# A change to a kernel

A Trainium2 kernel in raw Bass. Each change is traced through the code before it is run; then its result is given, and at the end why.

## The inputs

From the reference program:

~~~python
kernel_name = 'mk_flamingo_gated_d4_seqx_r8_5ed4c8'
~~~

The reference program's inputs, by name, type and shape:

~~~text
x: float32 [16, 128, 256]
ctx_2048: float32 [16, 128, 256]
g_xattn: float32 [4]
g_ffn: float32 [4]
L0_xattn_time_decay: float32 [256]
L0_xattn_time_first: float32 [256]
L0_ffn_input2: float32 [256, 256]
L0_ffn_scale: float32 []
L0_ffn_scale1: float32 []
L1_xattn_Wh: float32 [2, 128, 128]
L1_xattn_wg_w: float32 [256, 256]
L1_xattn_wo_w: float32 [256, 256]
L1_xattn_gn_gamma: float32 [256]
L1_xattn_gn_beta: float32 [256]
L1_ffn_gate_w: float32 [256, 32]
L1_ffn_wg: float32 [32, 256, 96]
L1_ffn_wu: float32 [32, 256, 96]
L1_ffn_wd: float32 [32, 96, 256]
L1_ffn_sg: float32 [256, 192]
L1_ffn_su: float32 [256, 192]
L1_ffn_sd: float32 [192, 256]
L2_ffn_gate_w: float32 [704, 256]
L2_ffn_up_w: float32 [704, 256]
L2_ffn_down_w: float32 [256, 704]
L2_ffn_gate_s: float32 [704]
L2_ffn_up_s: float32 [704]
L2_ffn_down_s: float32 [256]
L3_ffn_gate_w: float32 [1024, 256]
L3_ffn_gate_b: float32 [1024]
L3_ffn_val_w: float32 [1024, 256]
L3_ffn_val_b: float32 [1024]
L3_ffn_out_w: float32 [256, 1024]
L3_ffn_out_b: float32 [256]
~~~

## The kernel

This version passes the check below. Parts that the changes do not touch are left out, as marked.

~~~python
from contextlib import ExitStack
import concourse.bass as bass
from concourse import mybir
B, T, C = 16, 128, 256
P = 128
CH = C // P
GB = 4
NG = B // GB
W = GB * T
EPS = 1e-5
GN_EPS = 1e-3
F32 = mybir.dt.float32
# ... lines 13 to 19 left out
    def __init__(self, eng, sem, base=0, guard=None):
        self.eng, self.sem, self.base, self.guard, self.n = eng, sem, base, guard, 0
# ... lines 22 to 57 left out
    def sem(self, name):
        s = self.ctx.enter_context(self.nc.semaphore(f"{self.name}_{name}"))
        self.sems.append(s.num)
        return s
    def sb(self, name, shape, dt=F32):
        return self.ctx.enter_context(self.nc.sbuf_tensor(f"{self.name}_{name}", shape, dt))
# ... lines 64 to 67 left out
    def __init__(self, ph, stats, eps, scale=1.0):
        self.stats, self.eps, self.scale = stats, eps, scale
# ... lines 70 to 72 left out
        self.chain = ph.sem("norm_chain")
# ... lines 74 to 87 left out
        for _ in range(3):
# ... lines 89 to 101 left out
def load_phase(nc, ctx, a, g):
    ph = Phase(nc, ctx, "load")
    loaded = ph.sem("loaded")
# ... lines 105 to 124 left out
def wkv_phase(nc, ctx, a, g):
    ph = Phase(nc, ctx, "wkv")
# ... lines 127 to 137 left out
    sb = ph.sb("sb", [P, 2, CH, W])
    y = ph.sb("y", [P, 2, CH, W])
    psk = [ph.ps(f"k{i}", [P, CH, W]) for i in range(2)]
    psy = [ph.ps(f"y{i}", [P, GB, C]) for i in range(2)]
# ... lines 142 to 153 left out
    x_done = ph.sem("x_done")
    chain = ph.sem("chain")
# ... lines 156 to 249 left out
def fp8_phase(nc, ctx, a, g):
    ph = Phase(nc, ctx, "fp8")
# ... lines 252 to 255 left out
    scales = ph.sb("scales", [P, 2])
# ... lines 257 to 263 left out
    psy = [ph.ps(f"y{i}", [P, GB, C]) for i in range(2)]
    w_loaded = ph.sem("w_loaded")
    setup = ph.sem("setup")
    chain = ph.sem("chain")
# ... lines 268 to 272 left out
    x_done = ph.sem("x_done")
# ... lines 274 to 279 left out
    with nc.Block() as block:
# ... lines 281 to 285 left out
        def _(dve):
# ... lines 287 to 295 left out
            with dve.Fori(0, NG // 2) as j:
# ... lines 297 to 302 left out
                for k in range(2):
                    dve.wait_ge(y_ready, 2 * j + k + 1)
                    for i in range(GB):
# ... lines 306 to 308 left out
                        nc.vector.bn_stats(g.stats[:, b], g.x[:, b]).then_inc(x_done, 1)
            dve.wait_ge(x_done, B)
        @block.scalar
        def _(act):
            with act.Fori(0, NG // 2) as j:
                for k in range(2):
                    act.wait_ge(qt_made, 2 * j + k + 1)
                    nc.scalar.copy(qt[:, k], psq[k][:]).then_inc(qt_ready, 1)
# ... lines 317 to 334 left out
RH = 2
def retention_scores_phase(nc, ctx, a, g):
    ph = Phase(nc, ctx, "scores")
    norm = Norm(ph, g.stats, EPS)
    wh = ph.sb("wh", [P, RH, P])
# ... lines 340 to 343 left out
    xt = ph.sb("xt", [P, CH, W])
# ... lines 345 to 365 left out
    chain = ph.sem("chain")
    c_dram = a["ctx_t"].rearrange("h p (n w) -> n p h w", w=W)
    with nc.Block() as block:
        @block.sync
        def _(sp):
            sp.dma_start(wh[:], a["ret_wh"]).then_inc(w_loaded, 16)
# ... lines 372 to 398 left out
        def _(act):
            with act.Fori(0, NG) as n:
                act.wait_ge(xt_made, n + 1)
                nc.scalar.copy(xt[:], ps_a[:]).then_inc(xt_ready, 1)
                act.wait_ge(q_made, n + 1)
                nc.scalar.copy(qt[:], ps_b[:]).then_inc(q_ready, 1)
# ... lines 405 to 409 left out
        def _(pe):
            pe.wait_ge(w_loaded, 48)
            def group(j, k, first, last):
# ... lines 413 to 432 left out
                wide = ps_c[:].rearrange("p a b -> p (a b)")
# ... lines 434 to 445 left out
                wide = ps_b[:].rearrange("p a b -> p (a b)")
# ... lines 447 to 455 left out
def retention_out_phase(nc, ctx, a, g):
    ph = Phase(nc, ctx, "ret")
# ... lines 458 to 475 left out
    x_done = ph.sem("x_done")
    chain = ph.sem("chain")
# ... lines 478 to 480 left out
    with nc.Block() as block:
# ... lines 482 to 487 left out
        def _(act):
            with act.Fori(0, NG // 2) as j:
                for k in range(2):
                    act.wait_ge(o_made, 2 * j + k + 1)
                    dst = o[:, bass.ds((2 * j + k) * GB, GB)].rearrange("p b (h c) -> p h b c", h=RH)
                    nc.scalar.copy(dst, pso[k][:]).then_inc(o_ready, 1)
            with act.Fori(0, NG // 2) as j:
                for k in range(2):
                    act.wait_ge(yt_made, 2 * j + k + 1)
                    nc.scalar.copy(yt[:, k], pso[k][:].rearrange("p h b c -> p h (b c)")).then_inc(yt_ready, 1)
        @block.vector
        def _(dve):
# ... lines 500 to 506 left out
            with dve.Fori(0, NG // 2) as j:
                step = Steps(dve, chain, per * j)
                for k in range(2):
# ... lines 510 to 513 left out
                    step(nc.vector.tensor_tensor(yn[:, k], yn[:, k], over_batches(beta), ALU.add))
                    nc.vector.tensor_tensor(yn[:, k], yn[:, k], g.w[:, bass.ds(n * GB, GB)], ALU.mult).then_inc(
                        y_ready, 1)
                for k in range(2):
                    n = 2 * j + k
                    dve.wait_ge(z_ready, n + 1)
                    for i in range(GB):
                        b = n * GB + i
                        step(nc.vector.scalar_tensor_tensor(g.x[:, b], psz[k][:, i], g.gates[:, 1:2], g.x[:, b],
                                                            ALU.mult, ALU.add))
                        nc.vector.bn_stats(g.stats[:, b], g.x[:, b]).then_inc(x_done, 1)
            dve.wait_ge(x_done, B)
        @block.tensor
        def _(pe):
            for n in range(NG):
                if n >= 2:
                    pe.wait_ge(o_ready, n - 1)
                for h in range(RH):
                    ins = nc.tensor.matmul(pso[n % 2][:, h], g.at[:, h], g.v[:, n * GB:(n + 1) * GB, h * P:(h + 1) * P],
# ... lines 533 to 536 left out
            with pe.Fori(0, NG // 2) as j:
# ... lines 538 to 552 left out
def retention_phase(nc, ctx, a, g):
    ph = Phase(nc, ctx, "keep")
    g.v = ph.sb("v", [P, B, C])
    g.w = ph.sb("w", [P, B, C])
    g.at = ph.sb("at", [P, RH, T])
# ... lines 558 to 562 left out
NE, TOP, FE, FS = 32, 6, 96, 192
CR = 2 * (NE + 1)
PADS = 8
def split_norm(nc, ctx, a, g, name, router):
    ph = Phase(nc, ctx, name)
    norm = Norm(ph, g.stats, EPS)
    xn = ph.sb("xn", [P, 2, GB, C])
    xt = ph.sb("xt", [P, 2, CH, W])
    psx = [ph.ps(f"x{i}", [P, CH, W]) for i in range(2)]
# ... lines 572 to 574 left out
    high_ready = ph.sem("high_ready")
    low_ready = ph.sem("low_ready")
    if router:
# ... lines 578 to 584 left out
        parts = ph.sb("parts", [P, 2, GB, CR])
        psl = [ph.ps(f"l{i}", [P, GB, NE]) for i in range(2)]
        psc = [ph.ps(f"c{i}", [P, W]) for i in range(2)]
# ... lines 588 to 595 left out
        chain = ph.sem("chain")
        per = 2 * (GB + 3 + 1 + GB + 4 + 1)
    with nc.Block() as block:
# ... lines 599 to 603 left out
        def _(dve):
            norm.on_vector(nc, dve)
            if router:
# ... lines 607 to 610 left out
                nc.vector.memset(parts[:, :, :, CR - 1:CR], 0.0).then_inc(pads_ready, 1)
                dve.wait_ge(pads_ready, 4)
            with dve.Fori(0, NG // 2) as j:
# ... lines 614 to 617 left out
                if router:
                    step = Steps(dve, chain, per * j)
                    for k in range(2):
                        dve.wait_ge(scores_ready, 2 * j + k + 1)
                        for i in range(GB):
                            dve.sem_inc(passed, 1)
                            step(nc.vector.max(top[:, i], scores[:, k, i, 0:NE]))
                        step(nc.vector.tensor_reduce(total[:], top[:, :, 0:TOP], AX.X, ALU.add))
                        step(nc.vector.tensor_scalar(total[:], total[:], 1e-20, None, ALU.add))
                        step(nc.vector.reciprocal(total[:], total[:]))
                        step(nc.vector.tensor_copy(top[:, :, TOP:8], scores[:, k, :, NE:NE + 2]))
                        for i in range(GB):
                            dve.sem_inc(passed, 1)
# ... lines 631 to 634 left out
                        step(nc.vector.tensor_tensor(comb[:], comb[:], total[:].to_broadcast([P, GB, NE]), ALU.mult))
                        step(nc.vector.tensor_copy(comb_high[:], comb[:]))
                        step(nc.vector.tensor_copy(parts[:, k, :, 0:NE], comb_high[:]))
                        nc.vector.tensor_tensor(parts[:, k, :, NE + 1:2 * NE + 1], comb[:], comb_high[:],
                                                ALU.subtract).then_inc(parts_ready, 1)
        @block.scalar
        def _(act):
            with act.Fori(0, NG // 2) as j:
                for k in range(2):
                    n = 2 * j + k
                    act.wait_ge(xt_made, n + 1)
                    nc.scalar.copy(xt[:, k], psx[k][:]).then_inc(xt_ready, 1)
                    act.wait_ge(xt_ready, n + 1)
                    nc.scalar.copy(g.xh[:, :, bass.ds(n * W, W)], xt[:, k]).then_inc(high_ready, 1)
                if router:
# ... lines 650 to 653 left out
                    for k in range(2):
                        n = 2 * j + k
                        act.wait_ge(comb_made, n + 1)
                        nc.scalar.copy(g.cbt[:, bass.ds(n * W, W)], psc[k][0:CR, :]).then_inc(comb_ready, 1)
            act.wait_ge(high_ready, NG)
            if router:
                act.wait_ge(comb_ready, NG)
        @block.gpsimd
        def _(pool):
            with pool.Fori(0, NG // 2) as j:
                for k in range(2):
                    n = 2 * j + k
                    pool.wait_ge(high_ready, n + 1)
                    for h in range(CH):
                        nc.gpsimd.tensor_tensor(g.xl[:, h, bass.ds(n * W, W)], xt[:, k, h],
                                                g.xh[:, h, bass.ds(n * W, W)], ALU.subtract).then_inc(low_ready, 1)
            pool.wait_ge(low_ready, CH * NG)
        @block.tensor
        def _(pe):
            if router:
                pe.wait_ge(w_loaded, 16)
            with pe.Fori(0, NG // 2) as j:
                for k in range(2):
                    for i in range(GB):
                        pe.wait_ge(xn_ready, (2 * j + k) * GB + i + 1)
                        for h in range(CH):
                            ins = nc.tensor.transpose(psx[k][:, h, i * T:(i + 1) * T],
                                                      xn[:, k, i, h * P:(h + 1) * P], g.ident[:])
                    ins.then_inc(xt_made, 1)
                if router:
                    for k in range(2):
                        pe.wait_ge(xt_ready, 2 * j + k + 1)
                        for i in range(GB):
                            for h in range(CH):
                                ins = nc.tensor.matmul(psl[k][:, i], xt[:, k, h, i * T:(i + 1) * T], gate_w[:, h],
                                                       start=(h == 0), stop=(h == CH - 1))
                        ins.then_inc(logits_ready, 1)
                    for k in range(2):
                        pe.wait_ge(parts_ready, 2 * j + k + 1)
                        for i in range(GB):
                            ins = nc.tensor.transpose(psc[k][0:CR, i * T:(i + 1) * T], parts[:, k, i], g.ident[:])
# ... lines 695 to 718 stand in the diff
    hid_ready = ph.sem("hid_ready")
    hid_h_ready = ph.sem("hid_h_ready")
    hid_l_ready = ph.sem("hid_l_ready")
    down_done = ph.sem("down_done")
# ... lines 723 to 734 stand in the diff
        down = ph.sb("down", [P, C])
        scaled = ph.sb("scaled", [P, GB, C])
# ... lines 737 to 823 stand in the diff
                            u = starts[grp] + t
# ... lines 825 to 892 stand in the diff
    g.xl = ph.sb("xl", [P, CH, TOK], F32R)
    g.cbt = ph.sb("cbt", [CR, TOK], F32R)
    with ExitStack() as inner:
        split_norm(nc, inner, a, g, "router", True)
    with ExitStack() as inner:
        gated_ffn(nc, inner, a, g, "moe", [6, 6, 6, 4, 4], "moe_w", 5, combine="moe_sel")
def swiglu_phase(nc, ctx, a, g):
    ph = Phase(nc, ctx, "swi")
    g.xh = ph.sb("xh", [P, CH, TOK], F32R)
    g.xl = ph.sb("xl", [P, CH, TOK], F32R)
    with ExitStack() as inner:
        split_norm(nc, inner, a, g, "swi_norm", False)
    with ExitStack() as inner:
        gated_ffn(nc, inner, a, g, "ffn", [6], "swi_w", 6, scales=("swi_unit", "swi_down"))
HT = 8
BLK = 32
NBLK = P // BLK
NGRP = T // BLK
MAXROW = 3 * HT
SB = C // BLK
VC = (NBLK + 1) * 2 * HT
NS = 2 * NGRP
ON_VECTOR = (3, 7)
def channel_attention_phase(nc, ctx, a, g):
    ph = Phase(nc, ctx, "ca")
    norm = Norm(ph, g.stats, EPS)
    rstd_s = ph.sb("rstd_s", [P, B])
    sel_raw = ph.sb("sel_raw", [P, 2, NGRP, P])
    sel = ph.sb("sel", [P, 2, NGRP, P], F32R)
    spread = ph.sb("spread", [P, 2, C], F32R)
    pick = ph.sb("pick", [P, 2])
    kin = ph.sb("kin", [P, 2, NGRP, C])
    khi = ph.sb("khi", [P, NGRP, C], F32R)
    kst = ph.sb("kst", [P, 2, NGRP, C], F32R)
    kbd = [ph.sb(f"kbd{i}", [P, NGRP, NBLK, C], F32R) for i in range(2)]
    vin = ph.sb("vin", [P, 2, HT, SB * NGRP])
    vparts = ph.sb("vparts", [P, 2, 2, HT, SB * NGRP], F32R)
    vbd = [ph.sb(f"vbd{i}", [P, NBLK + 1, 2, HT, SB * NGRP], F32R) for i in range(2)]
# ... lines 931 to 942 left out
    at = ph.sb("at", [P, 2 * NGRP, NBLK, HT])
# ... lines 944 to 955 left out
    chain = ph.sem("chain")
# ... lines 957 to 970 left out
    high_ready = ph.sem("high_ready")
    low_ready = {True: ph.sem("low_by_vector"), False: ph.sem("low_by_pool")}
# ... lines 973 to 977 left out
    x_done = ph.sem("x_done")
# ... lines 979 to 982 left out
    def wait_low(eng, b, n):
        if n < 0:
            b, n = b - 1, n + NS
        if within(b):
            mine = n in ON_VECTOR
            same = [t for t in range(NS) if (t in ON_VECTOR) == mine]
            eng.wait_ge(low_ready[mine], len(same) * b + same.index(n) + 1)
    def take_low(eng, engine, b, n):
        mine = n in ON_VECTOR
        eng.wait_ge(high_ready, NS * b + n + 1)
        wait(eng, av_done, NS * b + n + 1 - BUFS)
        engine.tensor_tensor(prob_l[:, n % BUFS], prob[:, n % BUFS], prob_h[:, n % BUFS],
                             ALU.subtract).then_inc(low_ready[mine], 1)
    with nc.Block() as block:
        @block.sync
        def _(sp):
            sp.dma_start(sel_raw[:], a["ca_sel"]).then_inc(const_loaded, 16)
# ... lines 1000 to 1003 left out
            def body(b, k):
                other = (k + 1) % 2
                if within(b + 3):
                    wait(sp, kst_ready, b + 2)
                    sp.sem_inc(passed, 1)
                    wait(sp, vparts_ready, b + 2)
                    sp.sem_inc(passed, 1)
                    load(b + 3, other)
                def block_k(pair):
                    sp.wait_ge(kst_ready, b + 3)
                    sp.sem_inc(passed, 1)
                    wait(sp, s_made, NS * b + 4 * pair + 4)
                    sp.sem_inc(passed, 1)
                    for m in range(NBLK):
                        rows, grps = slice(BLK * m, BLK * (m + 1)), slice(2 * pair, 2 * pair + 2)
                        sp.dma_start(kbd[k][rows, grps, m].bitcast(F32), kst[rows, k, grps].bitcast(F32)).then_inc(kbd_ready[k][pair], 16)
                if within(b + 2):
                    block_k(0)
                if within(b + 1):
                    sp.wait_ge(vparts_ready, b + 2)
                    wait(sp, av_done, NS * (b - 1) + NS)
                    for m in range(NBLK):
                        rows = slice(BLK * m, BLK * (m + 1))
                        sp.dma_start(vbd[other][rows, m].bitcast(F32), vparts[rows, other].bitcast(F32)).then_inc(vbd_ready[other], 16)
                if within(b + 2):
                    block_k(1)
            body(-3, 1)
            sp.wait_ge(zeros_ready, 2 * (2 + NBLK))
            pipeline(sp, -2, B, B, 1, 3, body)
        @block.gpsimd
        def _(pool):
# ... lines 1035 to 1041 left out
            def body(b, k):
                for n in range(NS):
                    if within(b) and n not in ON_VECTOR:
                        take_low(pool, nc.gpsimd, b, n)
                    if n == 0 and within(b + 2):
                        pool.wait_ge(k_loaded[k], 16 * (b + 2 - k) + 32)
                        wait(pool, kst_ready, b + 2)
                        pool.sem_inc(passed, 1)
                        nc.gpsimd.tensor_scalar(khi[:], kin[:, k], pick[:, 1:2], 1.0, ALU.mult, ALU.mult).then_inc(
                            khi_ready, 1)
                    if n == 1 and within(b + 2):
                        if not isinstance(b, int) or b >= 0:
                            pool.wait_ge(vbd_ready[k], 32 * (b - k) + 64)
                        pool.sem_inc(passed, 1)
                        nc.gpsimd.tensor_scalar(vparts[:, k, 0], vin[:, k], 1.0, 0.0, ALU.mult, ALU.add).then_inc(
                            pool_chain, 1)
                        pool.wait_ge(pool_chain, b + 3)
                        nc.gpsimd.tensor_tensor(vparts[:, k, 1], vin[:, k], vparts[:, k, 0], ALU.subtract).then_inc(
                            vparts_ready, 1)
            pipeline(pool, -2, B, B, 1, 2, body)
        @block.vector
        def _(dve):
# ... lines 1064 to 1067 left out
            step(nc.vector.tensor_copy(sel[:], sel_raw[:]))
# ... lines 1069 to 1072 left out
            nc.vector.engine_nop().then_inc(const_ready, 1)
            def body(b, k):
                step = Steps(dve, chain, NDVE * (b + 2))
# ... lines 1076 to 1082 left out
                def add_max(batch, i, pair):
                    dve.wait_ge(rows_made, 2 * batch + pair + 1)
                    grps = slice(2 * pair, 2 * pair + 2)
                    nc.vector.tensor_tensor(qs_max[i][:, grps].rearrange("p g c -> p (g c)"), psq[:, pair],
                                            qs[i][:, grps].rearrange("p g c -> p (g c)"),
                                            ALU.add).then_inc(qm_ready, 1)
                def stack_k():
# ... lines 1090 to 1093 left out
                    nc.vector.scalar_tensor_tensor(kst[:, k], kin[:, k], pick[:, 0:1], khi[:], ALU.mult,
                                                   ALU.add).then_inc(kst_ready, 1)
                def make_q():
# ... lines 1097 to 1101 left out
                    nc.vector.tensor_tensor(ql[:], q[:], qh[:], ALU.subtract).then_inc(q_ready, 1)
# ... lines 1103 to 1111 left out
                def residual():
                    n = b - 2
                    dve.wait_ge(xt_made, b - 1)
                    nc.vector.scalar_tensor_tensor(g.x[:, n], psq[:, 1, 0:C], g.gates[:, 2:3], g.x[:, n], ALU.mult,
                                                   ALU.add).then_inc(x_done, 1)
# ... lines 1117 to 1137 left out
                if step.n < NDVE:
                    dve.sem_inc(chain, NDVE - step.n)
            pipeline(dve, -2, B + 1, B, 2, 2, body)
            dve.wait_ge(x_done, B)
            row_stats(nc, dve, g, stats_done)
        @block.scalar
        def _(act):
            def body(b, k):
                def evacuate(pair):
                    act.wait_ge(av_done, NS * (b - 1) + 4 * pair + 4)
                    if not isinstance(b, int) or b >= 2:
                        act.wait_ge(ot_made, b - 1)
                    nc.scalar.copy(osb[:, 2 * pair:2 * pair + 2], pso[0:VC, 2 * pair:2 * pair + 2]).then_inc(
                        o_ready, 1)
                for n in range(NS):
                    if within(b):
                        act.wait_ge(s_made, NS * b + n + 1)
                        wait_low(act, b, n - BUFS)
                        nc.scalar.activation(prob[:, n % BUFS], pss[:], ACT.Exp).then_inc(prob_ready, 1)
                    if n == 5 and within(b + 2):
                        act.wait_ge(qs_made, b + 3)
                        nc.scalar.copy(qs[k][:].rearrange("p g c -> p (g c)"),
                                       psq[:].rearrange("p a b -> p (a b)")).then_inc(qs_ready, 1)
                    if within(b):
                        act.wait_ge(prob_ready, NS * b + n + 1)
                        wait(act, av_done, NS * b + n + 1 - BUFS)
                        nc.scalar.copy(prob_h[:, n % BUFS], prob[:, n % BUFS]).then_inc(high_ready, 1)
                    if n in (0, 2) and within(b - 1):
                        evacuate(n // 2)
            pipeline(act, -2, B, B, 2, 2, body)
        @block.tensor
        def _(pe):
            pe.wait_ge(const_ready, 1)
            def body(b, k):
                other = (k + 1) % 2
                def stack_q():
                    pe.wait_ge(q_ready, b + 3)
                    wait(pe, qm_ready, 2 * (b + 1) + 1)
                    wait(pe, x_done, b - 1)
                    for grp in range(NGRP):
                        dst = psq[:, grp // 2, (grp % 2) * C:(grp % 2 + 1) * C]
# ... lines 1179 to 1181 left out
                def max_rows(batch, pair):
                    pe.wait_ge(max_done, NS * batch + 4 * pair + 4)
                    for grp in (2 * pair, 2 * pair + 1):
                        dst = psq[:, pair, (grp % 2) * C:(grp % 2 + 1) * C]
# ... lines 1186 to 1227 left out
                def transpose_sums():
# ... lines 1229 to 1231 left out
                    wait(pe, x_done, b - 1)
                    pe.sem_inc(passed, 1)
# ... lines 1234 to 1244 left out
                for n in range(NS):
# ... lines 1246 to 1251 left out
                    if n == 6 and within(b + 1):
                        if within(b + 2):
                            pe.wait_ge(qs_ready, b + 3)
                        wait(pe, x_done, b - 1)
# ... lines 1256 to 1271 left out
HH = P // HC
QH = HH // 2
NQ = HEADS // QH
def causal_attention_phase(nc, ctx, a, g):
    ph = Phase(nc, ctx, "causal")
# ... lines 1277 to 1320 left out
    x_done = ph.sem("x_done")
    chain = ph.sem("chain")
    NDVE = 2
    with nc.Block() as block:
        @block.sync
        def _(sp):
# ... lines 1327 to 1329 left out
            def body(b, k):
                wait(sp, kz_steps, HH * (b - 1))
                sp.sem_inc(passed, 1)
                wait(sp, vz_steps, CH * (b - 1))
                sp.sem_inc(passed, 1)
                sp.dma_start(kin[:, k], k_dram[b]).then_inc(kv_loaded[k], 16)
                sp.dma_start(vin[:, k], a["ctx"][b]).then_inc(kv_loaded[k], 16)
            pipeline(sp, 0, B - 1, B, 2, 0, body)
        @block.gpsimd
        def _(pool):
            pool.wait_ge(const_loaded, 32)
            pool.wait_ge(const_ready, 1)
            def body(b, k):
                other = (k + 1) % 2
                if within(b + 1):
                    wait(pool, av_done, NQ * b)
                    pool.sem_inc(passed, 1)
                    for h in range(CH):
                        cols = vz[other][:, h * HH:(h + 1) * HH].rearrange("p i c -> p (i c)")
                        diag = bass.AP(cols.tensor, cols.offset, [list(cols.ap[0]), [P + HC, HH], [1, HC]])
                        nc.gpsimd.tensor_scalar(
                            diag, vin[:, other, h * P:(h + 1) * P].rearrange("p (i c) -> p i c", c=HC), 1.0, 0.0,
                            ALU.mult, ALU.add).then_inc(vz_steps, 1)
                if within(b + 2):
                    pool.wait_ge(kv_loaded[k], 16 * (b + 2 - k) + 32)
                    wait(pool, s_made, CH * (b + 1))
                    pool.sem_inc(passed, 1)
                    for i in range(HH):
                        nc.gpsimd.tensor_scalar(kz[k][:, :, i], kin[:, k], hmask[:, i:i + 1], 1.0, ALU.mult,
                                                ALU.mult).then_inc(kz_steps, 1)
            pipeline(pool, -2, B, B, 1, 2, body)
        @block.vector
        def _(dve):
# ... lines 1363 to 1370 left out
            def body(b, k):
# ... lines 1372 to 1411 left out
        def _(act):
            def body(b, k):
                other = (k + 1) % 2
                def exponential(h):
                    n = CH * (b + 1) + h
                    act.wait_ge(s_ready, n + 1)
                    wait(act, pt_made, NQ * (b - 1) + 2 * h + 2)
                    wait(act, total_done, CH * (b - 1) + h + 1)
                    nc.scalar.activation(prob[other][:, h * HH:(h + 1) * HH], s[:, h], ACT.Exp).then_inc(prob_ready, 1)
                def transposed(u):
                    act.wait_ge(pt_made, NQ * b + u + 1)
                    wait(act, av_done, NQ * (b - 1) + u + 1)
                    nc.scalar.copy(pt[:, u * QH:(u + 1) * QH], psp[u % 2][:]).then_inc(pt_ready, 1)
                if within(b - 1):
                    act.wait_ge(av_done, NQ * b)
                    wait(act, xt_made, b - 1)
                    nc.scalar.copy(ot[:], pso[:]).then_inc(ot_ready, 1)
                for h in range(CH):
                    if within(b):
                        transposed(2 * h)
                        transposed(2 * h + 1)
                    if h == 1 and within(b + 2):
                        act.wait_ge(qt_made, b + 3)
                        nc.scalar.copy(qt[k][:], psq[:].rearrange("p (h t) -> p h t", t=T)).then_inc(qt_ready, 1)
                    if within(b + 1):
                        exponential(h)
            pipeline(act, -2, B, B, 2, 2, body)
        @block.tensor
        def _(pe):
            pe.wait_ge(const_ready, 1)
            def body(b, k):
                other = (k + 1) % 2
                def scores(h):
# ... lines 1445 to 1448 left out
                    for m in range(2):
                        dst = pss[h][:, 4 * m:4 * m + 4]
# ... lines 1451 to 1496 left out
HID = 4 * C
HB = HID // P
MAGIC_ROUND = 1.5 * 2.0 ** 23
def bit_phase(nc, ctx, a, g):
    ph = Phase(nc, ctx, "bit")
    norm = Norm(ph, g.stats, EPS)
    names = ("bit_gate_w", "bit_val_w", "bit_out_w")
    wide = CH * HID
# ... lines 1505 to 1521 left out
    hid = ph.sb("hid", [P, 2, HID])
# ... lines 1523 to 1538 left out
    chain = ph.sem("chain")
# ... lines 1540 to 1554 left out
    hid_ready = ph.sem("hid_ready")
    NDVE = 15
    with nc.Block() as block:
# ... lines 1558 to 1575 left out
        def _(dve):
# ... lines 1577 to 1592 left out
            def quantise(step, src, tmp, dst, n, k):
                m, inv, scale = (sx[:, k, 4 * n + i:4 * n + i + 1] for i in range(3))
# ... lines 1595 to 1600 left out
            def body(b, k):
# ... lines 1602 to 1628 left out
        def _(act):
            def body(b, k):
                other = (k + 1) % 2
                if within(b):
                    act.wait_ge(gv_made, b + 1)
                    act.wait_ge(sx_ready, b + 1)
                    wait(act, hid_ready, b - 1)
                    nc.scalar.activation(val[:, k], ps_v[:], ACT.Copy, scale=sx[:, k, 3:4]).then_inc(val_ready, 1)
                    act.wait_ge(pre_ready, b + 1)
                    nc.scalar.activation(act_g[:, k], pre[:, k], ACT.Silu).then_inc(silu_ready, 1)
                if within(b - 1):
                    act.wait_ge(ht_made, b)
                    wait(act, y_made, b - 2)
                    nc.scalar.copy(qht[:, other], ps_t[:]).then_inc(ht_ready, 1)
                if within(b + 2):
                    act.wait_ge(qt_made, b + 3)
                    wait(act, gv_made, b + 1)
                    nc.scalar.copy(qxt[:, k], ps_q[:]).then_inc(qt_ready, 1)
            pipeline(act, -2, B, B, 3, 2, body)
        @block.gpsimd
        def _(pool):
            pool.wait_ge(b_loaded, 48)
            def body(b, k):
                pool.wait_ge(val_ready, b + 1)
                nc.gpsimd.tensor_tensor(val[:, k], val[:, k], bias[1][:], ALU.add).then_inc(biased, 1)
                pool.wait_ge(silu_ready, b + 1)
                pool.wait_ge(biased, b + 1)
                wait(pool, h_ready, b - 1)
                nc.gpsimd.tensor_tensor(hid[:, k], act_g[:, k], val[:, k], ALU.mult).then_inc(hid_ready, 1)
            pipeline(pool, 0, B - 1, B, 2, 0, body)
        @block.tensor
        def _(pe):
# ... lines 1661 to 1667 left out
            def body(b, k):
                other = (k + 1) % 2
                if within(b + 1):
# ... lines 1671 to 1673 left out
                    for dst, w in ((ps_g, gate_w), (ps_v, val_w)):
                        for m in range(2):
                            cols = slice(m * HID // 2, (m + 1) * HID // 2)
# ... lines 1677 to 1701 left out
    ph = Phase(nc, ctx, "store")
# ... lines 1703 to 1721 left out
        g.gates = whole.sb("gates", [P, 8])
# ... lines 1723 to 1727 left out
def lay_out(x, ctx_2048, g_xattn, g_ffn, **w):
# ... lines 1729 to 1749 left out
    idx = np.arange(T)
# ... lines 1751 to 1755 left out
    def gated(gate, up, down, tiles):
        out = np.zeros((tiles, P, 3 * C), np.float32)
        for n, m in enumerate((gate, up)):
            wide = np.zeros((C, tiles * P), np.float32)
# ... lines 1760 to 1768 left out
    tiles = -(-units // P)
# ... lines 1770 to 1777 left out
    tiles = -(-inter // P)
    a["swi_w"] = gated(np.asarray(w["L2_ffn_gate_w"]).T, np.asarray(w["L2_ffn_up_w"]).T,
                       np.asarray(w["L2_ffn_down_w"]).T, tiles)
    unit = np.zeros((2, tiles * P), np.float32)
# ... lines 1782 to 1792 left out
    sel = np.zeros((P, 2, NGRP, NBLK, BLK // HT, HT), np.float32)
    for grp in range(NGRP):
# ... lines 1795 to 1799 left out
    part = np.arange(P) % BLK // HT
# ... lines 1801 to 1824 left out
~~~

## The check

Each version is built for the chip and then run in the instruction-level simulator with its race detector on. The run must end, and the outputs must be finite and agree with the reference within bounds. A version can fail by a data race, a semaphore race, a deadlock, NaN or inf, wrong values, a read of memory that it has not written, or a refusal by the build. The simulator fills memory that was never written with NaN and refuses most reads of bytes that still belong to an earlier tile.

## Change 1, to the kernel above

~~~diff
--- before.py
+++ after.py
@@ -695,24 +695,26 @@
                         ins.then_inc(comb_made, 1)
                 pe.wait_ge(low_ready, 2 * CH * j + 2 * CH)
 def gated_ffn(nc, ctx, a, g, name, groups, weights, gate, combine=None, scales=None):
+    assert all(n % 2 == 0 for n in groups) and sorted(groups, reverse=True) == list(groups)
     ph = Phase(nc, ctx, name)
     most = max(groups)
+    tiles = sum(groups)
     raw = ph.sb("raw", [P, most, 3 * C])
     high = [ph.sb(f"high{i}", [P, most, 3 * C], F32R) for i in range(min(2, len(groups)))]
     low = [ph.sb(f"low{i}", [P, most, 3 * C], F32R) for i in range(min(2, len(groups)))]
     silu = ph.sb("silu", [P, 2, W])
     prod = ph.sb("prod", [P, 2, W])
     hid = ph.sb("hid", [P, 2, W])
-    hid_h = ph.sb("hid_h", [P, 3, W], F32R)
-    hid_l = ph.sb("hid_l", [P, 3, W], F32R)
+    hid_h = ph.sb("hid_h", [P, 2, W], F32R)
+    hid_l = ph.sb("hid_l", [P, 2, W], F32R)
     psg = [ph.ps(f"g{i}", [P, W]) for i in range(2)]
     psu = [ph.ps(f"u{i}", [P, W]) for i in range(2)]
     psy = ph.ps("y", [P, GB * C])
     loaded = ph.sem("loaded")
     small_loaded = ph.sem("small_loaded")
+    small_ready = ph.sem("small_ready")
     high_ready = ph.sem("high_ready")
     low_ready = ph.sem("low_ready")
-    small_ready = ph.sem("small_ready")
     gu_made = ph.sem("gu_made")
     silu_ready = ph.sem("silu_ready")
     prod_ready = ph.sem("prod_ready")
@@ -723,12 +725,10 @@
     x_done = ph.sem("x_done")
     stats_done = ph.sem("stats_done")
     chain = ph.sem("chain")
-    tiles = sum(groups)
     if combine:
-        sel_raw = ph.sb("sel_raw", [CR, most * P])
+        sel_raw = ph.sb("sel_raw", [CR, tiles * P])
         sel = ph.sb("sel", [CR, tiles * P], F32R)
         psc = [ph.ps(f"c{i}", [P, W]) for i in range(2)]
-        sel_chain = ph.sem("sel_chain")
     if scales:
         unit = ph.sb("unit", [P, 2, tiles])
         down_in = ph.sb("down_in", [P, C])
@@ -737,87 +737,111 @@
     CHUNKS = TOK // W
     starts = [sum(groups[:i]) for i in range(len(groups))]
     counts = [CHUNKS * s for s in starts]
+    pieces = [0] + [groups[0] + (CHUNKS - 1) * sum(groups[1:i]) for i in range(1, len(groups))]
+    SMALLS = 2 if scales else 1
+    AHEAD = 2
+    def done(idx):
+        return AHEAD + idx + 1
     with nc.Block() as block:
         @block.sync
         def _(sp):
-            if scales:
-                sp.dma_start(unit[:], a[scales[0]]).then_inc(small_loaded, 16)
-                sp.dma_start(down_in[:], a[scales[1]]).then_inc(small_loaded, 16)
             for grp, n in enumerate(groups):
-                if combine:
-                    if grp:
-                        sp.wait_ge(small_ready, grp)
-                    sp.dma_start(sel_raw[:, 0:n * P], a[combine][:, starts[grp] * P:(starts[grp] + n) * P]).then_inc(
-                        small_loaded, 16)
                 if grp:
-                    sp.wait_ge(low_ready, grp)
-                sp.dma_start(raw[:, 0:n], a[weights][starts[grp]:starts[grp] + n].rearrange("n p w -> p n w")).then_inc(
-                    loaded, 16)
-        def split_high(act, grp):
-            n = groups[grp]
-            act.wait_ge(loaded, 16 * (grp + 1))
-            if grp >= 2:
-                act.wait_ge(down_done, 1 + counts[grp - 1])
-            nc.scalar.copy(high[grp % 2][:, 0:n], raw[:, 0:n]).then_inc(high_ready, 1)
-        def split_low(pool, grp):
-            n = groups[grp]
-            pool.wait_ge(high_ready, grp + 1)
-            if grp >= 2:
-                pool.wait_ge(down_done, 1 + counts[grp - 1])
-            nc.gpsimd.tensor_tensor(low[grp % 2][:, 0:n], raw[:, 0:n], high[grp % 2][:, 0:n], ALU.subtract).then_inc(
-                low_ready, 1)
+                    sp.wait_ge(low_ready, pieces[grp])
+                for t in range(n) if grp == 0 else [None]:
+                    part = slice(0, n) if t is None else slice(t, t + 1)
+                    src = a[weights][starts[grp] + part.start:starts[grp] + part.stop]
+                    sp.dma_start(raw[:, part], src.rearrange("n p w -> p n w")).then_inc(loaded, 16)
+                if grp == 0 and combine:
+                    sp.dma_start(sel_raw[:], a[combine]).then_inc(small_loaded, 16)
+                if grp == 0 and scales:
+                    sp.dma_start(unit[:], a[scales[0]]).then_inc(small_loaded, 16)
+                    sp.dma_start(down_in[:], a[scales[1]]).then_inc(small_loaded, 16)
+        def piece(grp, c, t):
+            cols = bass.ds((c - 1) * C, C)
+            n = groups[grp + 1]
+            into = (grp + 1) % 2
+            return [x[:, t, cols] for x in (raw, high[into], low[into])], pieces[grp + 1] + (c - 1) * n + t
+        def over_chunks(eng, grp, body, peel):
+            if peel == 0:
+                body(0)
+            with eng.Fori(1 if peel == 0 else 0, CHUNKS if peel == 0 else CHUNKS - 1) as c:
+                body(c)
+            if peel:
+                body(CHUNKS - 1)
         @block.scalar
         def _(act):
-            split_high(act, 0)
+            for t in range(groups[0]):
+                act.wait_ge(loaded, 16 * (t + 1))
+                nc.scalar.copy(high[0][:, t], raw[:, t]).then_inc(high_ready, 1)
             for grp, n in enumerate(groups):
-                if grp + 1 < len(groups):
-                    split_high(act, grp + 1)
-                with act.Fori(0, CHUNKS) as c:
+                def body(c):
                     for t in range(n):
                         idx = counts[grp] + n * c + t
                         act.wait_ge(gu_made, idx + 1)
-                        act.wait_ge(prod_ready, 1 + idx - 1 if t >= 2 else 1 + counts[grp] + n * c)
-                        kw = {"scale": unit[:, 0, starts[grp] + t:starts[grp] + t + 1]} if scales else {}
+                        act.wait_ge(prod_ready, done(idx - 2))
+                        u = starts[grp] + t
+                        kw = {"scale": unit[:, 0, u:u + 1]} if scales else {}
                         nc.scalar.activation(silu[:, t % 2], psg[t % 2][:], ACT.Silu, **kw).then_inc(silu_ready, 1)
-                        act.wait_ge(hid_ready, idx + 1)
-                        act.wait_ge(down_done, 1 + idx - 2 if t >= 3 else 1 + counts[grp] + n * c)
-                        nc.scalar.copy(hid_h[:, t % 3], hid[:, t % 2]).then_inc(hid_h_ready, 1)
+                        if grp + 1 < len(groups) and not isinstance(c, int) and t < groups[grp + 1]:
+                            (src, dst, _), before = piece(grp, c, t)
+                            act.wait_ge(loaded, 16 * (groups[0] + grp + 1))
+                            act.wait_ge(down_done, done(counts[grp] - 1))
+                            nc.scalar.copy(dst, src).then_inc(high_ready, 1)
+                        act.wait_ge(hid_ready, done(idx))
+                        act.wait_ge(down_done, done(idx - 2))
+                        nc.scalar.copy(hid_h[:, t % 2], hid[:, t % 2]).then_inc(hid_h_ready, 1)
+                over_chunks(act, grp, body, 0)
         @block.gpsimd
         def _(pool):
-            split_low(pool, 0)
             for grp, n in enumerate(groups):
-                if grp + 1 < len(groups):
-                    split_low(pool, grp + 1)
-                with pool.Fori(0, CHUNKS) as c:
+                def body(c):
                     for t in range(n):
                         idx = counts[grp] + n * c + t
                         pool.wait_ge(hid_h_ready, idx + 1)
-                        nc.gpsimd.tensor_tensor(hid_l[:, t % 3], hid[:, t % 2], hid_h[:, t % 3],
+                        nc.gpsimd.tensor_tensor(hid_l[:, t % 2], hid[:, t % 2], hid_h[:, t % 2],
                                                 ALU.subtract).then_inc(hid_l_ready, 1)
+                        if grp + 1 < len(groups) and not isinstance(c, int) and t < groups[grp + 1]:
+                            (src, part, dst), before = piece(grp, c, t)
+                            pool.wait_ge(high_ready, before + 1)
+                            nc.gpsimd.tensor_tensor(dst, src, part, ALU.subtract).then_inc(low_ready, 1)
+                over_chunks(pool, grp, body, 0)
         @block.vector
         def _(dve):
-            nc.vector.engine_nop().then_inc(prod_ready, 1)
-            nc.vector.engine_nop().then_inc(x_done, 1)
-            nc.vector.engine_nop().then_inc(hid_l_ready, 1)
+            for sem in (prod_ready, hid_ready, hid_l_ready, x_done):
+                dve.sem_inc(sem, AHEAD)
+            dve.wait_ge(small_loaded, 16 * SMALLS)
             if scales:
-                dve.wait_ge(small_loaded, 32)
                 nc.vector.tensor_scalar(down[:], down_in[:], g.gates[:, gate:gate + 1], None, ALU.mult).then_inc(
                     small_ready, 1)
                 dve.wait_ge(small_ready, 1)
+            for t in range(groups[0]):
+                dve.wait_ge(high_ready, t + 1)
+                nc.vector.tensor_tensor(low[0][:, t], raw[:, t], high[0][:, t], ALU.subtract).then_inc(low_ready, 1)
+                if combine and t == 0:
+                    nc.vector.tensor_copy(sel[:], sel_raw[:]).then_inc(small_ready, 1)
+            def residual(grp, c):
+                dve.wait_ge(down_done, done(counts[grp] + groups[grp] * (c + 1) - 1))
+                xs = g.x[:, bass.ds(c * GB, GB)]
+                ys = psy[:].rearrange("p (b c) -> p b c", c=C)
+                if scales:
+                    wide = down[:].rearrange("p (o c) -> p o c", o=1).to_broadcast([P, GB, C])
+                    nc.vector.tensor_tensor(scaled[:], ys, wide, ALU.mult).then_inc(chain, 1)
+                    dve.wait_ge(chain, CHUNKS * grp + c + 1)
+                    nc.vector.tensor_tensor(xs, scaled[:], xs, ALU.add).then_inc(x_done, 1)
+                else:
+                    nc.vector.scalar_tensor_tensor(xs, ys, g.gates[:, gate:gate + 1], xs, ALU.mult,
+                                                   ALU.add).then_inc(x_done, 1)
             for grp, n in enumerate(groups):
-                if combine:
-                    dve.wait_ge(small_loaded, 16 * (grp + 1))
-                    nc.vector.tensor_copy(sel[:, starts[grp] * P:(starts[grp] + n) * P], sel_raw[:, 0:n * P]).then_inc(
-                        small_ready, 1)
-                with dve.Fori(0, CHUNKS) as c:
+                def body(c):
                     for t in range(n):
                         idx = counts[grp] + n * c + t
                         dve.wait_ge(silu_ready, idx + 1)
-                        dve.wait_ge(hid_l_ready, 1 + idx - 1 if t >= 2 else 1 + counts[grp] + n * c)
+                        dve.wait_ge(hid_l_ready, done(idx - 2))
                         if combine:
                             nc.vector.tensor_tensor(prod[:, t % 2], silu[:, t % 2], psu[t % 2][:], ALU.mult).then_inc(
                                 prod_ready, 1)
-                            dve.wait_ge(prod_ready, 1 + idx + 1)
+                            dve.wait_ge(prod_ready, done(idx))
                             nc.vector.tensor_tensor(hid[:, t % 2], prod[:, t % 2], psc[t % 2][:], ALU.mult).then_inc(
                                 hid_ready, 1)
                         else:
@@ -825,68 +849,67 @@
                             nc.vector.scalar_tensor_tensor(hid[:, t % 2], psu[t % 2][:], unit[:, 1, u:u + 1],
                                                            silu[:, t % 2], ALU.mult, ALU.mult).then_inc(hid_ready, 1)
                             nc.vector.engine_nop().then_inc(prod_ready, 1)
-                    dve.wait_ge(down_done, 1 + counts[grp] + n * c + n)
-                    xs = g.x[:, bass.ds(c * GB, GB)]
-                    ys = psy[:].rearrange("p (b c) -> p b c", c=C)
-                    if scales:
-                        wide = down[:].rearrange("p (o c) -> p o c", o=1).to_broadcast([P, GB, C])
-                        nc.vector.tensor_tensor(scaled[:], ys, wide, ALU.mult).then_inc(chain, 1)
-                        dve.wait_ge(chain, CHUNKS * grp + c + 1)
-                        nc.vector.tensor_tensor(xs, scaled[:], xs, ALU.add).then_inc(x_done, 1)
-                    else:
-                        nc.vector.scalar_tensor_tensor(xs, ys, g.gates[:, gate:gate + 1], xs, ALU.mult,
-                                                       ALU.add).then_inc(x_done, 1)
-            dve.wait_ge(x_done, 1 + CHUNKS * len(groups))
+                        if t == 0:
+                            if not isinstance(c, int):
+                                residual(grp, c - 1)
+                            elif grp:
+                                residual(grp - 1, CHUNKS - 1)
+                over_chunks(dve, grp, body, 0)
+            residual(len(groups) - 1, CHUNKS - 1)
+            dve.wait_ge(x_done, AHEAD + CHUNKS * len(groups))
             row_stats(nc, dve, g, stats_done)
         @block.tensor
         def _(pe):
-            pe.sem_inc(down_done, 1)
+            pe.sem_inc(down_done, AHEAD)
+            pe.wait_ge(small_ready, 1)
+            def up(grp, c, t):
+                n, wh, wl = groups[grp], high[grp % 2], low[grp % 2]
+                idx = counts[grp] + n * c + t
+                pe.wait_ge(hid_ready, done(idx - 2))
+                if grp == 0:
+                    pe.wait_ge(low_ready, t + 1)
+                else:
+                    pe.wait_ge(low_ready, pieces[grp] + (CHUNKS - 2) * n + t + 1)
+                cols = bass.ds(c * W, W)
+                for dst, off in ((psg[t % 2], 0), (psu[t % 2], C)):
+                    m = 0
+                    for h in range(CH):
+                        at = slice(off + h * P, off + (h + 1) * P)
+                        for wt, xt in ((wh, g.xh), (wl, g.xh), (wh, g.xl)):
+                            ins = nc.tensor.matmul(dst[:], wt[:, t, at], xt[:, h, cols], start=(m == 0),
+                                                   stop=(m == 3 * CH - 1))
+                            m += 1
+                if combine:
+                    u = starts[grp] + t
+                    ins = nc.tensor.matmul(psc[t % 2][:], sel[:, u * P:(u + 1) * P], g.cbt[:, cols], start=True,
+                                           stop=True)
+                ins.then_inc(gu_made, 1)
+            def down_product(grp, c, t):
+                n, wh, wl = groups[grp], high[grp % 2], low[grp % 2]
+                idx = counts[grp] + n * c + t
+                pe.wait_ge(hid_l_ready, done(idx))
+                if t == 0:
+                    pe.wait_ge(x_done, AHEAD + CHUNKS * grp + c)
+                for i in range(GB):
+                    at = slice(i * T, (i + 1) * T)
+                    for m, (ht, wt) in enumerate(((hid_h, wh), (hid_h, wl), (hid_l, wh))):
+                        ins = nc.tensor.matmul(psy[:, i * C:(i + 1) * C], ht[:, t % 2, at], wt[:, t, 2 * C:3 * C],
+                                               start=(t == 0 and m == 0 and i % 2 == 0),
+                                               stop=(t == n - 1 and m == 2), skip_group_check=True)
+                ins.then_inc(down_done, 1)
+            for t in range(2):
+                up(0, 0, t)
             for grp, n in enumerate(groups):
-                wh, wl = high[grp % 2], low[grp % 2]
-                pe.wait_ge(low_ready, grp + 1)
-                if combine:
-                    pe.wait_ge(small_ready, grp + 1)
-                def up(c, t):
-                    idx = counts[grp] + n * c + t
-                    if t >= 2:
-                        pe.wait_ge(hid_ready, idx - 1)
-                    elif not (grp == 0):
-                        pe.wait_ge(hid_ready, counts[grp] + n * c)
-                    else:
-                        pe.wait_ge(prod_ready, 1 + counts[grp] + n * c)
-                        pe.wait_ge(down_done, 1 + counts[grp] + n * c)
-                    cols = bass.ds(c * W, W)
-                    for dst, off in ((psg[t % 2], 0), (psu[t % 2], C)):
-                        m = 0
-                        for h in range(CH):
-                            at = slice(off + h * P, off + (h + 1) * P)
-                            for wt, xt in ((wh, g.xh), (wl, g.xh), (wh, g.xl)):
-                                ins = nc.tensor.matmul(dst[:], wt[:, t, at], xt[:, h, cols], start=(m == 0),
-                                                       stop=(m == 3 * CH - 1))
-                                m += 1
-                    if combine:
-                        u = starts[grp] + t
-                        ins = nc.tensor.matmul(psc[t % 2][:], sel[:, u * P:(u + 1) * P], g.cbt[:, cols], start=True,
-                                               stop=True)
-                    ins.then_inc(gu_made, 1)
-                def down_product(c, t):
-                    idx = counts[grp] + n * c + t
-                    pe.wait_ge(hid_l_ready, 1 + idx + 1)
-                    if t == 0:
-                        pe.wait_ge(x_done, 1 + CHUNKS * grp + c)
-                    for i in range(GB):
-                        at = slice(i * T, (i + 1) * T)
-                        for m, (ht, wt) in enumerate(((hid_h, wh), (hid_h, wl), (hid_l, wh))):
-                            ins = nc.tensor.matmul(psy[:, i * C:(i + 1) * C], ht[:, t % 3, at], wt[:, t, 2 * C:3 * C],
-                                                   start=(t == 0 and m == 0 and i % 2 == 0),
-                                                   stop=(t == n - 1 and m == 2), skip_group_check=True)
-                    ins.then_inc(down_done, 1)
-                with pe.Fori(0, CHUNKS) as c:
-                    for t in range(n + 2):
-                        if t < n:
-                            up(c, t)
-                        if t >= 2:
-                            down_product(c, t - 2)
+                def body(c):
+                    for t in range(n):
+                        if t + 2 < n:
+                            up(grp, c, t + 2)
+                        elif not isinstance(c, int):
+                            up(grp, c + 1, t + 2 - n)
+                        elif grp + 1 < len(groups):
+                            up(grp + 1, 0, t + 2 - n)
+                        down_product(grp, c, t)
+                over_chunks(pe, grp, body, CHUNKS - 1)
 def experts_phase(nc, ctx, a, g):
     ph = Phase(nc, ctx, "exp")
     g.xh = ph.sb("xh", [P, CH, TOK], F32R)
~~~

### Trace

1. The hunks, in diff order.
 - Header: an assert on `groups`; `tiles` moves up; `hid_h`/`hid_l` shrink from 3 to 2 slots; `small_ready` only moves.
 - Combine setup: `sel_raw` grows to `[CR, tiles * P]`; `sel_chain` goes.
 - Constants: `pieces`, `SMALLS`, `AHEAD`, `done`.
 - sync: group 0 of `raw` arrives in one DMA per tile on `loaded`, later groups in one DMA each; the small loads follow the weights.
 - scalar/gpsimd: `split_high`/`split_low` become pieces inside chunks 1 to 3.
 - vector: `sem_inc` presets, group 0 `low`, one `sel` copy, `residual` delayed to the next chunk's tile 0.
 - tensor: `up` runs two tiles ahead, across chunks and groups.

2. Constants. TOK = 2048 and W = 512, so CHUNKS = 4. For moe: tiles 26, `starts` 0, 6, 12, 18, 22; `counts` 0, 24, 48, 72, 88; `pieces` 0, 6, 24, 42, 54. All sizes are even and descending, so the assert holds and `t % 2` equals idx parity across groups. For `[6]`, `pieces` is [0] and only `high[0]`, `low[0]` exist; every use of `grp + 1` is guarded.

3. Space. Does `sel_raw` still fit? It grows from 3072 to 13312 bytes per partition; `hid_h` and `hid_l` each lose 2048, net +6144. Visible moe total: xh, xl, cbt 40960; raw, high, low 92160; silu, prod, hid 12288; hid_h, hid_l 8192; sel_raw, sel 26624; that is 180224. `g.x` adds 16384 if fp32, giving 196608, with small whole-kernel tensors left out. The Trainium skill's SBUF page gives about 208 KiB usable, 212992 bytes. No overflow shows. PSUM stays at 2+2+2+2 banks.

4. Weight load of group 0. SP runs `sp.dma_start(raw[:, part], ...).then_inc(loaded, 16)` for t = 0..5 with no wait between. ACT runs `act.wait_ge(loaded, 16 * (t + 1))`, then `nc.scalar.copy(high[0][:, t], raw[:, t])`. At t = 0 the wait is for 16 while six DMAs are in flight, all adding to `loaded`. Does 16 mean that tile 0 landed? The Trainium skill's DMA page says each of up to 16 engines posts its own +1, that completion is not FIFO per issuing engine, and that two DMAs in flight on one semaphore can let a wait pass before the earlier transfer has landed. For example, 15 increments from tile 0 and one from tile 1 give 16 with part of `raw[:, 0]` unwritten. The same holds for 32, 48, 64 and 80; only 96 is a full total. Nothing on SP or ACT separates them: SP's first wait is `low_ready >= 6`, after all six. The replaced code had one `loaded` DMA in flight, each later one behind `low_ready`. This stays open as a fault: a wait that different increments can meet, with a read of `raw` behind it.

5. Other DMA waits. `small_loaded` is waited for at 16 (one DMA) or 32 (both), full totals. For group 1 ACT waits 16 * 7, the total of all DMAs then issued; SP issues group 2 only after `low_ready >= 24`, so 112 cannot be met early. Group 2 waits 128 and so on. These close.

6. Preset counts. `for sem in (prod_ready, hid_ready, hid_l_ready, x_done): dve.sem_inc(sem, AHEAD)`. At idx 0 ACT waits `prod_ready >= done(-2)` = 1, at idx 1 it waits 2: both met by the preset. `hid_l_ready` gets increments from both DVE and Pool; can Pool's come first? Pool waits for `hid_h_ready`, which needs ACT past `hid_ready >= done(0)` = 3, which needs a DVE product placed after the presets. Ordered. `down_done` is preset and raised by PE alone.

7. Startup. PE waits for `small_ready >= 1`. In combine DVE gives it after `low[0][:, 0]`, having waited for `small_loaded` 16; with scales the `down` product gives it. ACT needs only `loaded` for its six `high` copies. SP does not wait before the small loads. No cycle; `sel` and `down` are written before any read.

8. Steady ring. PE issues up0, up1, up2, down0, up3, down1. For idx 4: `up` waits `hid_ready >= done(2)`, so the DVE product of idx 2 has read `psu` and `psc`, and it waited for the silu that read `psg`. ACT's `hid_h` waits `down_done >= done(2)`, so PE has finished slot 0; that down waited for `hid_l`, so Pool also read slot 0. DVE's `hid` waits `hid_l_ready >= done(2)`, covering both readers of `hid`. Two slots suffice. Down 2 follows up 4 on PE and needs only `hid_l` 2, so there is no cycle.

9. Residual delay. At c = 1, t = 0 of group 0, idx 6: DVE makes hid 6, then waits `down_done >= done(5)`. PE has up 8 behind hid 6, issued after down 5, so down 5 is free to run; then down 6 waits `x_done >= 2 + 1`, given by that residual. `psy` is therefore not overwritten while read. The group change calls `residual(grp - 1, 3)`; the last call follows the loops, and the total 2 + 4 * len agrees. `chain` counts 4 * grp + c + 1 match; `scaled` is rewritten only after a down that waited for the previous `x_done`.

10. Pieces of later groups. During group 0, c = 1, t = 0: before = 6; ACT raises `high_ready` to 7, and Pool waits 7, raising `low_ready` to 7. c = 3, t = 5 gives 24 = `pieces[2]`. ACT places the piece before the same tile's `hid_h`, and Pool takes it after that tile's `hid_l`, so neither blocks. In group 1 the target is slot 0: ACT waits `down_done >= done(23)`, all of group 0, so PE no longer reads `high[0]` or `low[0]`; Pool follows through `high_ready`.

11. Group crossing on PE. At body(3), t = 4, `up(1, 0, 0)` waits `low_ready >= 6 + 12 + 0 + 1` = 19, the piece c = 3, t = 0, which Pool makes beside an earlier tile. For group 3 (four tiles), 42 + 8 + 1 = 51 is piece c = 3, t = 0 likewise. The offset `(c - 1) * C` covers 0, 256 and 512, the whole 3C. Closed.

12. New operands: DVE's `low` subtracts two same-partition SBUF tensors, the former Pool operation on another engine; piece copies are plain sub-ranges. No illegal operand shows.

13. Weighing. The ring, the residual delay and the group prefetch all close. What remains is step 4: intermediate values of `loaded` are waited for while six DMAs can raise it. It is present in the first `gated_ffn` call regardless of data. The unsafe wait comes before the stale read it permits, so a semaphore race is the expected report, with a data race on `raw` second. The doubt is whether the detector treats DMAs of one queue as ordered.

Verdict before the run: it fails with a semaphore race (chance of passing: 27 in 100).

### Result

The version failed with a semaphore race.

~~~text
SemaphoreRace: Activation (I-2552) waits for semaphore $173 moe_loaded >= 16, which can be met by SP (I-2534) (incremented it to 16) and also by SP (I-2539) (incremented it to 96): on hardware the wait may pass after either.
~~~

## Trying a fix

Step 4 found this fault. The message's wait for `moe_loaded` >= 16 on Activation is tile 0's; its SP increments to 16 and 96 bracket the six tile DMAs in flight. Each group 0 tile needs its own count; later groups keep `loaded`, starting from zero.

~~~diff
--- before.py
+++ after.py
@@ -712,4 +712,5 @@
     psy = ph.ps("y", [P, GB * C])
     loaded = ph.sem("loaded")
+    tile_loaded = [ph.sem(f"tile_loaded{t}") for t in range(groups[0])]
     small_loaded = ph.sem("small_loaded")
     small_ready = ph.sem("small_ready")
@@ -752,5 +753,6 @@
                     part = slice(0, n) if t is None else slice(t, t + 1)
                     src = a[weights][starts[grp] + part.start:starts[grp] + part.stop]
-                    sp.dma_start(raw[:, part], src.rearrange("n p w -> p n w")).then_inc(loaded, 16)
+                    landed = loaded if t is None else tile_loaded[t]
+                    sp.dma_start(raw[:, part], src.rearrange("n p w -> p n w")).then_inc(landed, 16)
                 if grp == 0 and combine:
                     sp.dma_start(sel_raw[:], a[combine]).then_inc(small_loaded, 16)
@@ -773,5 +775,5 @@
         def _(act):
             for t in range(groups[0]):
-                act.wait_ge(loaded, 16 * (t + 1))
+                act.wait_ge(tile_loaded[t], 16)
                 nc.scalar.copy(high[0][:, t], raw[:, t]).then_inc(high_ready, 1)
             for grp, n in enumerate(groups):
@@ -786,5 +788,5 @@
                         if grp + 1 < len(groups) and not isinstance(c, int) and t < groups[grp + 1]:
                             (src, dst, _), before = piece(grp, c, t)
-                            act.wait_ge(loaded, 16 * (groups[0] + grp + 1))
+                            act.wait_ge(loaded, 16 * (grp + 1))
                             act.wait_ge(down_done, done(counts[grp] - 1))
                             nc.scalar.copy(dst, src).then_inc(high_ready, 1)
~~~

Each tile semaphore receives one DMA, so 16 is its full total. On `loaded`, group 1 brings 16; group 2 brings 32 only after `low_ready` reaches 24, after every ACT wait for 16. Six more semaphores per call are needed, and whether the budget allows them rests partly on left-out lines. Race reports hidden by the first are the other risk; the ring and the group prefetch recount cleanly, so a pass is likelier. Chance of passing: 82 in 100.

The patched version passed the check.

The pass confirms the separate counts in the build and the simulator; the patched version was not run on a chip. The patch cures the fault: each group 0 copy waits for the full total of its own transfer. It adds no wait and keeps the six separate DMAs, so no overlap is given up. Its price is six semaphores per call; with the single group `[6]`, `loaded` stays unused.

## Why change 1 failed

The deciding rule is in the Trainium skill's DMA page: two DMAs in flight on one semaphore let a wait for an intermediate total pass early. Before the change, each load on `loaded` after the first was issued behind `low_ready`, so each wait asked for the full total of the DMAs issued so far.

A run on a chip could give wrong values: the same page reports stale reads on trn2 from this pattern, and ACT could copy unlanded weights into `high[0]`. This kernel was not run on one.

The trace in hindsight. The trace's forecast of a semaphore race was right. Steps 4 and 5 decided it and hold: intermediate totals in group 0, full totals elsewhere. Recounted: `pieces` 0, 6, 24, 42, 54; `counts` 0, 24, 48, 72, 88; the visible moe sum 180224, and 196608 with `g.x`. Step 3 left out small whole-kernel tensors and took `g.x` as fp32, since their lines, but for that of `g.gates`, are left out. Step 13's doubt, whether the detector treats DMAs of one queue as ordered, is settled: it does not for this wait. No run reported the data race on `raw` that step 13 placed second; in the patched version each copy waits for its own tile's semaphore. That version also keeps the ring, the delayed residual and the pieces.

To carry over. When several DMAs that raise one semaphore can be in flight together, check that no wait asks for an intermediate total of it; a transfer waited for singly needs its own semaphore, or must be waited for before the next one on that semaphore is issued.
